# A change to a kernel

A Trainium2 kernel in raw Bass. Each change is traced through the code before it is run; then its result is given, and at the end why.

## The inputs

From the reference program:

~~~python
kernel_name = 'mk_early_fusion_d1_tok_img1024_r4_65bcc5'
~~~

The reference program's inputs, by name, type and shape:

~~~text
x: float32 [32, 1, 256, 256]
txt: float32 [32, 77, 256]
L0_attn_W_qkv: float32 [768, 256]
L0_attn_b_qkv: float32 [768]
L0_attn_W_out: float32 [256, 256]
L0_attn_b_out: float32 [256]
L0_ffn_fast_b: float32 [16, 16]
L0_ffn_w_fc: float32 [1024, 256]
L0_ffn_w_proj: float32 [256, 1024]
L0_ffn_u: float32 [1024, 16]
L0_ffn_v: float32 [16, 256]
L0_ffn_gate: float32 []
~~~

## The kernel

This version passes the check below. Parts that the changes do not touch are left out, as marked.

~~~python
from contextlib import ExitStack
import numpy as np
import concourse.bass as bass
from concourse import mybir
F32 = mybir.dt.float32
BF16 = mybir.dt.bfloat16
F32R = mybir.dt.float32r
I32 = mybir.dt.int32
U16 = mybir.dt.uint16
ALU = mybir.AluOpType
ACT = mybir.ActivationFunctionType
AX = mybir.AxisListType
B, IMG, TXT, D = 32, 256, 77, 256
S = IMG + TXT
P = 128
ROWS = [P, P, S - 2 * P]
NT = len(ROWS)
SP3 = NT * P
H, HD = 16, 16
HID, RANK = 1024, 16
NC = D // P
NM = HID // P
EPS = 1e-5
STEPS = 16
PAIRS = H // 2
GROUPS = H // 4
RING = 8
NQ = 2 * NC
SE = S + 1
Q_PARTS = [0, 0, 1, 1, 0, 2]
K_PARTS = [0, 1, 0, 1, 2, 0]
KPROD = HD * len(Q_PARTS)
KLIN = KPROD + 3 * NT
KMAX = KLIN + 3
FFN_EVEN, FFN_ODD = {}, {}
GENERAL = {
    0: [("y2", "late"), ("pv3", "prev")],
    1: [("v01", "own"), ("v2", "own"), ("otok3", "prev"), ("mt1", "own")],
    2: [("xt0", "next"), ("xt1", "next"), ("qk0", "next"), ("ont1", "prev")],
    3: [("qk1", "next"), ("proj0", "prev"), ("proj1", "prev")],
    4: [("qk2", "next")],
    5: [("pv0", "own"), ("mt2", "own")],
    6: [("x2t0", "prev"), ("x2t1", "prev"), ("otok0", "own"), ("qk3", "next")],
    7: [("ffn0", "prev"), ("ffn1", "prev")],
    8: [("ffn2", "prev"), ("ffn3", "prev")],
    9: [("pv1", "own"), ("mt3", "own")],
    10: [("otok1", "own"), ("ffn4", "prev")],
    11: [("ont0", "own"), ("ffn5", "prev")],
    12: [("ffn6", "prev"), ("ffn7", "prev")],
    13: [("pv2", "own"), ("mt0", "next")],
    14: [("otok2", "own"), ("y0", "prev")],
    15: [("y1", "prev")],
}
WEIGHTS = {0: ["low_bv"], 1: ["low01"], 2: ["low23"], 3: ["low45"], 4: ["low67"],
           6: ["w1t0"], 7: ["w1t1"], 8: ["w1t2"], 9: ["w1t3"], 11: ["scale2"],
           14: ["w2t0", "w2t1"], 15: ["w2t2", "w2t3"]}
SQUARE_STEPS = {8: 0, 9: 2, 12: 4, 13: 6}
USES = [use for s in range(STEPS) for use in GENERAL[s] + [(name, "weights") for name in WEIGHTS.get(s, ())]]
BANKS = 2
EVERY = [name for name, part in USES if part != "weights"]
ONCE = [name for name, part in USES if part == "weights"]
BANK_OF = {name: i % BANKS for names in (EVERY, ONCE) for i, name in enumerate(names)}
LOOP_FIRST, LOOP_END = 2, B - 2
UNITS = [[("max", 0, 0), ("exp", 0, 1), ("max", 1, 2)],
         [("exp", 1, 0), ("max", 2, 1), ("exp", 2, 2)]]
LEAD = 4
def parts_of(it):
    if not isinstance(it, int):
        return ("own", "prev", "late", "next", "load")
    here = (("own", 0 <= it < B), ("prev", 1 <= it <= B), ("late", 2 <= it <= B + 1), ("next", it < B - 1),
            ("load", it < B - 2), ("weights", it == 0))
    return tuple(p for p, on in here if on)
def has(part, it):
    return part in parts_of(it)
def uses_in(k, it, before=None):
    n = 0
    for name, part in USES:
        if name == before:
            break
        n += BANK_OF[name] == k and part in parts_of(it)
    return n
def bank_uses_before(name, it, back=0):
    if back and isinstance(it, int):
        return bank_uses_before(name, it - 1)
    k = BANK_OF[name]
    whole = it if isinstance(it, int) else LOOP_FIRST
    n = sum(uses_in(k, i) for i in range(-1, whole)) + uses_in(k, it, before=name)
    if isinstance(it, int):
        return n
    return (it - LOOP_FIRST) * uses_in(k, it) + n - back * uses_in(k, it)
def max_of(it, p):
    if p < PAIRS - LEAD:
        return (it, p + LEAD) if has("own", it) else None
    return (it + 1, p + LEAD - PAIRS) if has("next", it) else None
def exp_of(it, p):
    return (it, p) if has("own", it) else None
def slot_uses(it, p, second):
    if isinstance(it, int):
        if it == -1:
            return p - (PAIRS - LEAD)
        if it == B - 1 and p >= PAIRS - LEAD:
            return LEAD + 2 * PAIRS * it + 2 * (PAIRS - LEAD) + p - (PAIRS - LEAD)
    return it * (2 * PAIRS) + (LEAD + 2 * p + second)
def slot_uses_max(n, p, second):
    return slot_uses(n - 1, p + PAIRS - LEAD, second) if p < LEAD else slot_uses(n, p - LEAD, second)
def early_fusion_kernel(nc, x, txt, wqkvT, bqk, q_scale, bv, woT, bo, fast_bT, w_fc, w_proj, uT, v, gate, q_rows,
                        k_rows, out):
    ctx = ExitStack()
    with ctx:
        def sb(name, shape, dt=F32):
            return ctx.enter_context(nc.sbuf_tensor(name, shape, dt))
        def psum(name, shape):
            return ctx.enter_context(nc.psum_tensor(name, shape, F32))
        def sem(name):
            return ctx.enter_context(nc.semaphore(name))
        def pair(name, shape):
            return [sb(f"{name}_{part}", shape, F32R) for part in ("high", "low")]
        wqkv = pair("wqkv", [P, NC, 3 * D])
        wo = pair("wo", [P, NC, D])
        w1T = pair("w1T", [P, NC, HID])
        w2T = sb("w2T", [P, NM, D], F32R)
        scale2_bc = sb("scale2_bc", [P, D])
        qscale_sb = sb("qscale_sb", [P, NC])
        bqk_sb = sb("bqk_sb", [P, NQ])
        bias_bc = sb("bias_bc", [P, 2, D])
        ident = sb("ident", [P, P])
        ident_bf = sb("ident_bf", [P, P], BF16)
        diagonal = sb("diagonal", [P, 2, P], BF16)
        mhalf = sb("mhalf", [P, NT])
        imgA = sb("imgA", [P, 2, IMG + 1])
        imgB = sb("imgB", [P, 2, IMG + 1])
        edges = sb("edges", [P, 2, 2, IMG])
        h_new = sb("h_new", [P, NT, D])
        h_bias = sb("h_bias", [P, NT, D])
        h_old = sb("h_old", [P, NT, D])
        stats = sb("stats", [P, 2, NT, 6])
        moments = sb("moments", [P, 2, NT, 2])
        var_eps = sb("var_eps", [P, 2, NT])
        rstd = sb("rstd", [P, 2, NT])
        xn = sb("xn", [P, NT, D])
        xT = pair("xT", [P, NC, SP3])
        qk = sb("qk", [P, NQ, S])
        qk_parts = sb("qk_parts", [P, 3, NQ, S], BF16)
        q_aug = sb("q_aug", [KMAX, H, S], BF16)
        k_aug = sb("k_aug", [KMAX, H, S], BF16)
        row_max = sb("row_max", [P, 2, NT, 4])
        max_rest = sb("max_rest", [P, 2, NT, 4])
        max_parts = sb("max_parts", [P, 2, NT, 3, 4], BF16)
        max_rows = sb("max_rows", [12, 2, S], BF16)
        v_sb = sb("v_sb", [P, NT, H, 32])
        probsT = sb("probsT", [P, RING, NT, S])
        oT = sb("oT", [P, SP3])
        recip = sb("recip", [P, NT, 4])
        o_norm = sb("o_norm", [P, NT, D])
        o_normT = pair("o_normT", [P, NC, SP3])
        h_mid = sb("h_mid", [P, NT, D])
        x2 = sb("x2", [P, NT, D])
        x2T = pair("x2T", [P, NC, SP3])
        relu_T = sb("relu_T", [P, 4, S])
        with ExitStack() as scratch:
            def early(name, shape):
                return scratch.enter_context(nc.sbuf_tensor(name, shape, F32))
            w1_nat = early("w1_nat", [P, NM, D])
            w2_nat = early("w2_nat", [P, NC, HID])
            scale2_cols = early("scale2_cols", [P, NC, P])
            low_bv = early("low_bv", [RANK, D])
            bias_row = early("bias_row", [1, 2 * D + 1])
        act_T = pair("act_T", [P, NM, S])
        y_sb = x2
        flat = probsT[:, :, :, :].rearrange("p r t s -> p (r t s)")
        wqkv_raw = flat[:, 0:NC * 3 * D].rearrange("p (c n) -> p c n", c=NC)
        wo_raw = flat[:, NC * 3 * D:NC * 4 * D].rearrange("p (c n) -> p c n", c=NC)
        old_flat = h_old[:, :, :].rearrange("p t d -> p (t d)")
        steps_i = old_flat[:, 0:2 * P].bitcast(I32)
        steps_f = old_flat[:, 2 * P:4 * P]
        relu_flat = relu_T[:, :, :].rearrange("p a b -> p (a b)")
        ternary = relu_flat[:, 0:HID]
        low_v = relu_flat[0:RANK, HID:HID + D]
        low_bT = relu_flat[0:RANK, HID + D:HID + D + RANK]
        low_uT = [t[0:RANK, :, :].rearrange("p a b -> p (a b)")[:, 0:HID // 2] for t in (x2, h_mid)]
        gate_bc = sb("gate_bc", [P, 1])
        scale1 = sb("scale1", [P, NM])
        half1 = sb("half1", [P, 2, NM])
        scale2 = sb("scale2", [P, NC])
        half2 = sb("half2", [P, 2, NC])
        slot = [psum(f"slot{k}", [P, 2, 512]) for k in range(3)]
        bank = [psum(f"bank{k}", [P, 512]) for k in range(BANKS)]
        waits_met = sem("waits_met")
        qkv_loaded = sem("qkv_loaded")
        ffn_loaded = sem("ffn_loaded")
        rows_loaded = sem("rows_loaded")
        pool_step = sem("pool_step")
        consts_ready = sem("consts_ready")
        tables_ready = sem("tables_ready")
        rows_ready = sem("rows_ready")
        dve_step = sem("dve_step")
        w2_ready = sem("w2_ready")
        bias_scaled = sem("bias_scaled")
        scale2_ready = sem("scale2_ready")
        filled = [sem(f"bank_filled{k}") for k in range(BANKS)]
        drained = [sem(f"bank_drained{k}") for k in range(BANKS)]
        scored = [sem(f"slot_scored{k}") for k in range(3)]
        emptied = [sem(f"slot_emptied{k}") for k in range(3)]
        tokens_loaded = sem("tokens_loaded")
        edges_ready = sem("edges_ready")
# ... lines 206 to 232 left out
        def fill_wait(eng, name, it):
            n = bank_uses_before(name, it)
            if not (isinstance(n, int) and n == 0):
                eng.wait_ge(drained[BANK_OF[name]], n)
        def take_wait(eng, name, it, back=0):
            eng.wait_ge(filled[BANK_OF[name]], bank_uses_before(name, it, back) + 1)
        def wait_alone(eng, semaphore, value):
            eng.wait_ge(semaphore, value)
            if not isinstance(value, int):
                eng.sem_inc(waits_met, 1)
        def step_taken(eng, name, it, back=0):
            wait_alone(eng, drained[BANK_OF[name]], bank_uses_before(name, it, back) + 1)
        def exps_done(eng, b, g):
            wait_alone(eng, emptied[2], slot_uses(b, 2 * g + 1, 1) + 1)
        def maxima_done(eng, n, g):
            wait_alone(eng, emptied[1], slot_uses_max(n, 2 * g + 1, 1) + 1)
        def scores_done(eng, b, g):
            wait_alone(eng, scored[2], slot_uses(b, 2 * g + 1, 1) + 1)
        def rows(t):
            return ROWS[t]
        def slope(h):
            return float(np.power(np.float32(2.0), np.float32(-8.0 * h / H)))
        def iterations(eng, body):
            for it in range(-1, LOOP_FIRST):
                body(it)
            with eng.Fori(LOOP_FIRST, LOOP_END) as it:
                body(it)
            for it in range(LOOP_END, B + 2):
                body(it)
        block = ctx.enter_context(nc.Block())
        @block.sync
        def _(sp):
            sp.sem_inc(stored, 32)
            def load_tokens(n):
                img = x[n, 0]
                sp.dma_start(imgA[:, :, 0:IMG], img.rearrange("(t p) c -> p t c", p=P)).then_inc(tokens_loaded, 16)
                sp.dma_start(imgB[:, 0, 0:IMG], img[1:P + 1, :]).then_inc(tokens_loaded, 16)
                sp.dma_start(imgB[0:112, 1, 0:IMG], img[P + 1:P + 113, :]).then_inc(tokens_loaded, 16)
                sp.dma_start(imgB[112:127, 1, 0:IMG], img[P + 113:IMG, :]).then_inc(tokens_loaded, 16)
                sp.dma_start(h_new[0:TXT, 2, :], txt[n]).then_inc(tokens_loaded, 16)
            def load_weights():
# ... lines 274 to 279 left out
                sp.dma_start(wo_raw, woT.rearrange("(c p) n -> p c n", p=P)).then_inc(qkv_loaded, 16)
                sp.dma_start(q_aug[KPROD:KLIN, :, :].bitcast(U16), q_rows).then_inc(rows_loaded, 16)
                sp.dma_start(k_aug[KPROD:KMAX, :, :].bitcast(U16), k_rows).then_inc(rows_loaded, 16)
                sp.dma_start(w1_nat[:, :, :], w_fc.rearrange("(m p) d -> p m d", p=P)).then_inc(ffn_loaded, 16)
                sp.dma_start(w2_nat[:, :, :], w_proj.rearrange("(c p) m -> p c m", p=P)).then_inc(ffn_loaded, 16)
# ... lines 285 to 288 left out
            def load_aug(g, part):
                half, lo = g // 2, 64 * (g % 2)
                for aug, used, n in ((q_aug, Q_PARTS, 2 * half), (k_aug, K_PARTS, 2 * half + 1)):
                    for i in (i for i, p in enumerate(used) if p == part):
                        sp.dma_start(aug[HD * i:HD * (i + 1), 4 * g:4 * g + 4, :],
                                     qk_parts[lo:lo + 64, part, n, :]).then_inc(aug_loaded[g], 16)
            def load_max(name, g, it):
                step_taken(sp, name, it)
                sp.dma_start(q_aug[KLIN:KMAX, 4 * g:4 * g + 4, :],
                             max_rows[:, g % 2, :]).then_inc(max_loaded[g], 16)
            def body(it):
# ... lines 300 to 327 left out
                    load_tokens(it + 2)
                if has("next", it):
                    if has("own", it):
                        scores_done(sp, it, 1)
                    for part in range(3):
                        load_aug(1, part)
                if has("own", it):
                    load_max("mt3", 3, it)
                if has("next", it):
                    if has("own", it):
                        scores_done(sp, it, 2)
                    for part, ready in enumerate((high_ready, middle_ready, low_part_ready)):
                        wait_alone(sp, ready, 2 * nxt + 2)
                        load_aug(2, part)
                    load_max("mt0", 0, it)
                    if has("own", it):
                        scores_done(sp, it, 3)
                    for part in range(3):
                        load_aug(3, part)
            sp.wait_ge(consts_ready, 1)
            load_tokens(0)
            load_weights()
            iterations(sp, body)
            sp.wait_ge(stored, 32 * (B + 1))
        @block.gpsimd
        def _(pool):
            pool.memset(imgA[:, :, :], 0.0)
            pool.memset(imgB[:, :, :], 0.0)
            pool.memset(h_new[:, :, :], 0.0).then_inc(consts_ready, 1)
            pool.iota(steps_i[:, 0:P], pattern=[[1, P]], base=0, channel_multiplier=-1)
            pool.iota(steps_i[:, P:2 * P], pattern=[[-1, P]], base=0, channel_multiplier=1).then_inc(pool_step, 1)
            pool.memset(mhalf[:, :], -0.5)
            pool.memset(ident[:, :], 0.0).then_inc(pool_step, 1)
            pool.memset(oT[:, :], 1.0)
            pool.memset(row_max[:, :, :, :], 0.0)
            pool.memset(v_sb[:, :, :, HD:HD + 1], 1.0)
            pool.memset(v_sb[:, :, :, HD + 1:32], 0.0)
            pool.wait_ge(pool_step, 2)
            pool.affine_select(out=ident[:, :], in_=ident[:, :], compare_op=ALU.not_equal, fill=1.0,
                               base=0, pattern=[[-1, P]], channel_multiplier=1).then_inc(consts_ready, 1)
            def make_rstd(k, n):
                wait_alone(pool, moments_done[k], n + 1)
                pool.tensor_scalar(var_eps[:, k, :], moments[:, k, :, 1], EPS, None, ALU.add).then_inc(eps_added[k], 1)
                pool.wait_ge(eps_added[k], n + 1)
                pool.tensor_tensor(rstd[:, k, :], var_eps[:, k, :], mhalf[:, :], ALU.pow).then_inc(rstd_ready[k], 1)
            def low_squares(it, m):
                wait_alone(pool, square_high, (it - 1) * 4 + m // 2 + 1)
                pool.tensor_tensor(act_T[1][:, m:m + 2, :], relu_T[:, m % 4:m % 4 + 2, :],
                                   act_T[0][:, m:m + 2, :].bitcast(F32), ALU.subtract).then_inc(squares_ready, 1)
            def differences(n):
                wait_alone(pool, tokens_loaded, n * 80 + 80)
                pool.tensor_tensor(edges[:, 0, :, :], imgA[:, :, 0:IMG], imgB[:, :, 1:IMG + 1], ALU.subtract)
                pool.tensor_tensor(edges[:, 1, :, :], imgB[:, :, 0:IMG], imgA[:, :, 1:IMG + 1],
                                   ALU.subtract).then_inc(edges_ready, 1)
            def image_tokens(n):
                wait_alone(pool, edges_abs, n + 1)
                pool.tensor_tensor(edges[:, 0, :, :], edges[:, 0, :, :], edges[:, 1, :, :],
                                   ALU.add).then_inc(edges_sum, 1)
                wait_alone(pool, edges_sum, n + 1)
                pool.tensor_scalar(h_new[:, 0:2, :], edges[:, 0, :, :], 0.0, 1.0, ALU.max,
                                   ALU.min).then_inc(tokens_ready, 1)
            def split_maxima(n, g):
                maxima_done(pool, n, g)
                k, done = g % 2, n * (4 * GROUPS) + 4 * g
                parts = max_parts[:, k, :, :, :]
                pool.tensor_copy(parts[:, :, 0, :], row_max[:, k, :, :]).then_inc(max_step, 1)
                wait_alone(pool, max_step, done + 1)
                pool.tensor_tensor(max_rest[:, k, :, :], row_max[:, k, :, :], parts[:, :, 0, :],
                                   ALU.subtract).then_inc(max_step, 1)
                wait_alone(pool, max_step, done + 2)
# ... lines 398 to 401 left out
            def rest(nxt, half):
                wait_alone(pool, high_ready, 2 * nxt + half + 1)
                two = slice(2 * half, 2 * half + 2)
                pool.tensor_tensor(qk[:, two, :], qk[:, two, :], qk_parts[:, 0, two, :],
                                   ALU.subtract).then_inc(rest_ready, 1)
            def low_part(nxt, half):
                wait_alone(pool, middle_ready, 2 * nxt + half + 1)
                two = slice(2 * half, 2 * half + 2)
                pool.tensor_tensor(qk_parts[:, 2, two, :], qk[:, two, :], qk_parts[:, 1, two, :],
                                   ALU.subtract).then_inc(low_part_ready, 1)
            def body(it):
# ... lines 413 to 415 left out
                if has("late", it):
                    step_taken(pool, "y2", it)
                    pool.tensor_tensor(y_sb[:, :, :], y_sb[:, :, :], h_mid[:, :, :], ALU.add).then_inc(y_summed, 1)
                if has("next", it):
                    rest(nxt, 0)
# ... lines 421 to 424 left out
                if has("next", it):
# ... lines 426 to 428 left out
                    pool.tensor_tensor(h_bias[:, :, :], h_new[:, :, :],
                                       bias_bc[:, 1:2, :].to_broadcast([P, NT, D]),
                                       ALU.add).then_inc(h_bias_ready, 1)
                    rest(nxt, 1)
                if has("own", it):
# ... lines 434 to 461 left out
        def _(act):
            act.wait_ge(consts_ready, 2)
            def take(name, it, dst, rows_=P, **how):
                take_wait(act, name, it)
                k = BANK_OF[name]
                act.activation(dst, bank[k][0:rows_, 0:dst.shape[-1]], how.pop("func", ACT.Copy),
                               **how).then_inc(drained[k], 1)
            def take_high(name, it, dst, high):
                take_wait(act, name, it)
                act.activation(dst, bank[BANK_OF[name]][:, 0:SP3], ACT.Copy).then_inc(high, 1)
            def take_qk(j, it):
                take(f"qk{j}", it, qk[:, j, :], func=ACT.Identity, bias=bqk_sb[:, j:j + 1],
                     scale=qscale_sb[:, j // 2:j // 2 + 1] if j % 2 == 0 else 1.0)
            def take_maxima(name, it, g):
                take(name, it, max_rows[:, g % 2, :], rows_=12)
            def take_pv(g, it):
                name = f"pv{g}"
                take_wait(act, name, it)
                before = f"otok{(g - 1) % 4}"
                if g == 3:
                    take_wait(act, before, it, back=1)
                elif has("prev", it) or g:
                    take_wait(act, before, it)
                k = BANK_OF[name]
                act.activation(oT[:, 0:S], bank[k][:, 0:S], ACT.Copy).then_inc(drained[k], 1)
            def abs_edges(n):
                wait_alone(act, edges_ready, n + 1)
                act.activation(edges[:, :, :, :], edges[:, :, :, :], ACT.Abs).then_inc(edges_abs, 1)
            def exps(b, p, t, k, second):
                act.wait_ge(scored[k], slot_uses(b, p, second) + 1)
                for i in range(2):
                    h = 2 * p + i
                    last = act.activation(probsT[0:rows(t), h % RING, t, :], slot[k][0:rows(t), i, 0:S], ACT.Exp,
                                          scale=slope(h))
                last.then_inc(emptied[k], 1)
            def body(it):
                for s in range(STEPS):
                    p, second = s // 2, s % 2
                    for what, t, k in UNITS[second]:
                        if what == "exp" and (got := exp_of(it, p)):
                            exps(*got, t, k, second)
                    if s in SQUARE_STEPS and has("prev", it):
# ... lines 504 to 510 left out
                    for name, part in GENERAL[s]:
                        if not has(part, it):
                            continue
                        kind, n = name[:-1], int(name[-1])
                        if kind == "pv":
                            take_pv(n, it)
                        if kind == "mt":
                            take_maxima(name, it, n)
                        if kind == "xt":
                            take_high(name, it, xT[0][:, n, :], xT_high)
                        if kind == "ont":
                            take_high(name, it, o_normT[0][:, n, :], o_normT_high)
                        if kind == "x2t":
                            take_high(name, it, x2T[0][:, n, :], x2T_high)
                        if kind == "qk":
                            take_qk(n, it)
                        if kind == "ffn" and n % 2 == 0:
                            if not (isinstance(it, int) and it == 1 and n < 4):
                                wait_alone(act, squares_ready, (it - 1) * 4 + n // 2 - 1)
                            take(name, it, relu_T[:, n % 4, :], func=ACT.Relu)
            abs_edges(0)
            act.wait_ge(bias_scaled, 1)
            iterations(act, body)
        @block.vector
        def _(dve):
            steps = [0]
            def step(ins):
                steps[0] += 1
                ins.then_inc(dve_step, 1)
                dve.wait_ge(dve_step, steps[0])
            def split(parts, src, where):
                step(dve.tensor_copy(parts[0][where], src))
                return dve.tensor_tensor(parts[1][where], src, parts[0][where].bitcast(F32), ALU.subtract)
            everything = (slice(None), slice(None), slice(None))
            def tables():
                dve.wait_ge(pool_step, 1)
                step(dve.tensor_copy(steps_f, steps_i))
                dve.tensor_scalar(diagonal[:, :, :].rearrange("p a b -> p (a b)"), steps_f, 0.0, -2.0, ALU.max,
                                  ALU.mult)
                dve.wait_ge(consts_ready, 2)
                dve.tensor_copy(ident_bf[:, :], ident[:, :]).then_inc(tables_ready, 1)
            def ternary_scale(w, width, scale, half):
                step(dve.tensor_reduce(scale[:, :], w, AX.X, ALU.add, apply_absolute_value=True))
                step(dve.tensor_scalar(scale[:, :], scale[:, :], 1.0 / width, 1e-5, ALU.mult, ALU.max))
                dve.tensor_scalar(half[:, 0, :], scale[:, :], 0.5, None, ALU.mult)
                step(dve.tensor_scalar(half[:, 1, :], scale[:, :], -0.5, None, ALU.mult))
            def ternary_sign(dst, tmp, w, half, i):
                step(dve.tensor_scalar(tmp, w[:, i, :], half[:, 1, i:i + 1], None, ALU.is_lt))
                return dve.scalar_tensor_tensor(out=dst, in0=w[:, i, :], scalar=half[:, 0, i:i + 1], in1=tmp,
                                                op0=ALU.is_gt, op1=ALU.subtract)
            def ternary_fc(s):
                if s == 6:
                    dve.wait_ge(ffn_loaded, 16 * 6)
                    ternary_scale(w1_nat[:, :, :], D, scale1, half1)
                for m in {8: (0, 1), 10: (2, 3), 12: (4, 5), 14: (6, 7)}.get(s, ()):
                    tern = ternary[:, (m % 4) * D:(m % 4 + 1) * D]
                    step(ternary_sign(tern, tern, w1_nat, half1, m))
                    step(dve.tensor_tensor(tern, tern, w1_nat[:, m, :], ALU.subtract))
                    step(dve.tensor_tensor(w1_nat[:, m, :], w1_nat[:, m, :], tern, ALU.add))
            def prepare_fc(s):
                if s == 0:
                    take("low_bv", 0, lambda ps: dve.tensor_scalar(low_bv[:, :], ps[0:RANK, 0:D], gate_bc[0:RANK, :],
                                                                   None, ALU.mult))
                if 1 <= s <= NM // 2:
                    for m in (2 * s - 2, 2 * s - 1):
                        name = f"low{m - m % 2}{m - m % 2 + 1}"
                        take_wait(dve, name, 0)
                        last = dve.scalar_tensor_tensor(
                            out=w1_nat[:, m, :], in0=w1_nat[:, m, :], scalar=scale1[:, m:m + 1],
                            in1=bank[BANK_OF[name]][:, (m % 2) * D:(m % 2 + 1) * D], op0=ALU.mult, op1=ALU.add)
                        if m % 2:
                            last.then_inc(drained[BANK_OF[name]], 1)
                if 6 <= s <= 9:
                    n = s - 6
                    m = 4 * (n % 2)
                    take(f"w1t{n}", 0, lambda ps: split(
                        w1T, ps[:, :], (slice(None), n // 2, slice(m * P, (m + 4) * P))))
            def prepare_proj(s):
                if s == 10:
                    ternary_scale(w2_nat[:, :, :], HID, scale2, half2)
                    for c in range(NC):
                        last = dve.tensor_copy(scale2_cols[:, c, :], scale2[:, c:c + 1].to_broadcast([P, P]))
                    last.then_inc(scale2_ready, 1)
                if s in (12, 13):
                    step(ternary_sign(w2_nat[:, s - 12, :], ternary, w2_nat, half2, s - 12))
                if s == 13:
                    dve.sem_inc(w2_ready, 1)
                if s in (14, 15):
                    for n in (2 * (s - 14), 2 * (s - 14) + 1):
                        take(f"w2t{n}", 0, lambda ps: dve.tensor_copy(
                            w2T[:, 2 * n:2 * n + 2, :].rearrange("p m d -> p (m d)"), ps[:, :]))
                if s == 11:
                    take("scale2", 0, lambda ps: dve.tensor_copy(scale2_bc[:, :], ps[:, 0:D]))
            def take(name, it, fn):
                take_wait(dve, name, it)
                k = BANK_OF[name]
                fn(bank[k]).then_inc(drained[k], 1)
            def take_low(name, it, parts, c, high, n):
                take_wait(dve, name, it)
                wait_alone(dve, high, n)
                k = BANK_OF[name]
                dve.tensor_tensor(parts[1][:, c, :], bank[k][:, 0:SP3], parts[0][:, c, :].bitcast(F32),
                                  ALU.subtract).then_inc(drained[k], 1)
            def maxima(n, p, t, k, second):
                if p % 2 == 0 and t == 0 and not (isinstance(n, int) and n == 0 and p < 4):
                    wait_alone(dve, max_step, n * (4 * GROUPS) + (4 * (p // 2) - 4))
                wait_alone(dve, scored[k], slot_uses_max(n, p, second) + 1)
                dve.tensor_reduce(row_max[0:rows(t), (p // 2) % 2, t, 2 * (p % 2):2 * (p % 2) + 2],
                                  slot[k][0:rows(t), :, 0:S], AX.X, ALU.max).then_inc(emptied[k], 1)
            def layer_norm(k, src, n):
                for t in range(NT):
                    last = dve.bn_stats(stats[:, k, t, :], src[:, t, :])
                last.then_inc(stats_done[k], 1)
                wait_alone(dve, stats_done[k], n + 1)
                for t in range(NT):
                    last = dve.bn_aggr(moments[:, k, t, :], stats[:, k, t, :])
                last.then_inc(moments_done[k], 1)
            def normalize(k, dst, src, n, ready):
                wait_alone(dve, rstd_ready[k], n + 1)
                wait_alone(dve, moments_done[k], n + 1)
                for t in range(NT):
                    last = dve.tensor_scalar(dst[:, t, :], src[:, t, :], moments[:, k, t, 0:1],
                                             rstd[:, k, t:t + 1], ALU.subtract, ALU.mult)
                last.then_inc(ready, 1)
            def take_v(name, it, t, n):
                take(name, it, lambda ps: dve.tensor_tensor(
                    v_sb[:, t:t + n, :, 0:HD],
                    ps[:, 0:n * D].rearrange("p (t h c) -> p t h c", t=n, h=H),
                    bias_bc[:, 0, :].rearrange("p (t h c) -> p t h c", t=1, h=H).to_broadcast([P, n, H, HD]),
                    ALU.add))
            def head_outputs(b, g, it):
                name = f"otok{g}"
                take_wait(dve, name, it)
                k = BANK_OF[name]
                ps = bank[k][:, 0:SP3].rearrange("p (t j c) -> p t j c", t=NT, j=4)
                dve.reciprocal(recip[:, :, :], ps[:, :, :, HD]).then_inc(recip_ready, 1)
                wait_alone(dve, recip_ready, b * 4 + g + 1)
                dve.tensor_tensor(o_norm[:, :, 64 * g:64 * g + 64].rearrange("p t (j c) -> p t j c", j=4),
                                  ps[:, :, :, 0:HD],
                                  recip[:, :, :].rearrange("p t (j c) -> p t j c", c=1).to_broadcast([P, NT, 4, HD]),
                                  ALU.mult).then_inc(drained[k], 1)
            def take_general(name, it):
                nxt, prv = it + 1, it - 1
                kind, n = name[:-1], int(name[-1])
                if kind == "y":
                    take(name, it, lambda ps: dve.tensor_tensor(
                        y_sb[0:rows(n), n, :], ps[0:rows(n), 0:D], scale2_bc[0:rows(n), :], ALU.mult))
                if name == "v01":
                    take_v(name, it, 0, 2)
                if name == "v2":
                    take_v(name, it, 2, 1)
                if kind == "otok":
                    head_outputs(prv if n == 3 else it, n, it)
                if kind == "xt":
                    take_low(name, it, xT, n, xT_high, nxt * NC + n + 1)
                if kind == "ont":
                    take_low(name, it, o_normT, n, o_normT_high, (prv if n else it) * NC + n + 1)
                if kind == "x2t":
                    take_low(name, it, x2T, n, x2T_high, prv * NC + n + 1)
                if name == "proj0":
# ... lines 671 to 673 left out
                    take(name, it, lambda ps: dve.tensor_tensor(
                        h_mid[:, 0:2, :].rearrange("p t d -> p (t d)"), ps[:, :],
                        h_old[:, 0:2, :].rearrange("p t d -> p (t d)"), ALU.add))
                if name == "proj1":
                    take(name, it, lambda ps: dve.tensor_tensor(h_mid[:, 2, :], ps[:, 0:D], h_old[:, 2, :], ALU.add))
                if kind == "ffn" and n % 2:
                    if not (isinstance(it, int) and it == 1 and n < 4):
                        wait_alone(dve, squares_ready, (it - 1) * 4 + n // 2 - 1)
                    take(name, it, lambda ps: dve.tensor_scalar(relu_T[:, n % 4, :], ps[:, 0:S], 0.0, None, ALU.max))
            def high_part(nxt, it, half):
                for j in (2 * half, 2 * half + 1):
                    step_taken(dve, f"qk{j}", it)
                two = slice(2 * half, 2 * half + 2)
                dve.tensor_copy(qk_parts[:, 0, two, :], qk[:, two, :]).then_inc(high_ready, 1)
            def middle_part(nxt, half):
                wait_alone(dve, rest_ready, 2 * nxt + half + 1)
                two = slice(2 * half, 2 * half + 2)
                dve.tensor_copy(qk_parts[:, 1, two, :], qk[:, two, :]).then_inc(middle_ready, 1)
            def body(it):
                nxt, prv = it + 1, it - 1
                for s in range(STEPS):
                    p, second = s // 2, s % 2
                    for what, t, k in UNITS[second]:
                        if what == "max" and (got := max_of(it, p)):
                            maxima(*got, t, k, second)
                    if s == 4:
                        if has("next", it):
                            high_part(nxt, it, 0)
                        if has("prev", it):
                            step_taken(dve, "proj1", it)
                            layer_norm(1, h_mid, prv)
                    if s == 5:
                        if has("next", it):
                            middle_part(nxt, 0)
                        if has("prev", it):
                            wait_alone(dve, stored, it * 32)
                            normalize(1, x2, h_mid, prv, x2_ready)
                    for name, part in GENERAL[s]:
                        if has(part, it):
# ... lines 713 to 725 left out
                    if s == 15 and has("load", it):
                        normalize(0, xn, h_new, it + 2, xn_ready)
                    if isinstance(it, int) and it == -1:
                        ternary_fc(s)
                        if s == 5:
# ... lines 731 to 734 left out
            def split_wo():
                step(split(wo, wo_raw, everything))
            tables()
            dve.wait_ge(qkv_loaded, 16 * 7)
            dve.tensor_tensor(bqk_sb[:, 0:NQ:2], bqk_sb[:, 0:NQ:2], qscale_sb[:, :], ALU.mult).then_inc(bias_scaled, 1)
            step(split(wqkv, wqkv_raw, everything))
            dve.wait_ge(tokens_ready, 1)
            layer_norm(0, h_new, 0)
            normalize(0, xn, h_new, 0, xn_ready)
            dve.wait_ge(rows_ready, 2)
            iterations(dve, body)
        @block.tensor
        def _(pe):
# ... lines 748 to 750 left out
            def prepare_fc(s):
                if s == 0:
                    pe.wait_ge(ffn_loaded, 16 * 6)
                    fill("low_bv", 0, lambda ps: pe.matmul(ps[0:RANK, 0:D], low_bT, low_v, start=True, stop=True))
                if 1 <= s <= NM // 2:
                    if s == 1:
                        step_taken(pe, "low_bv", 0)
                    def low_rank(ps, m):
                        for i in range(2):
                            last = pe.matmul(ps[:, i * D:(i + 1) * D],
                                             low_uT[m // 4][:, ((m + i) % 4) * P:((m + i) % 4 + 1) * P], low_bv[:, :],
                                             start=True, stop=True)
                        return last
                    fill(f"low{2 * s - 2}{2 * s - 1}", 0, lambda ps: low_rank(ps, 2 * s - 2))
# ... lines 765 to 771 left out
            def prepare_proj(s):
# ... lines 773 to 777 left out
                if s == 11:
                    pe.wait_ge(scale2_ready, 1)
                    def scale_row(ps):
                        for c in range(NC):
                            last = pe.matmul(ps[:, c * P:(c + 1) * P], scale2_cols[:, c, :], ident[:, :], start=True,
                                             stop=True)
                        return last
                    fill("scale2", 0, scale_row)
            def transpose_four(ps, blocks):
                for i, src in enumerate(blocks):
                    last = pe.transpose(ps[:, i * P:(i + 1) * P], src, ident[:, :])
                return last
            def scores(it, p, second):
                for what, t, k in UNITS[second]:
                    got = max_of(it, p) if what == "max" else exp_of(it, p)
                    if not got:
                        continue
                    n, q = got
                    g, first = q // 2, q % 2 == 0 and t == 0
                    if first and what == "max":
                        wait_alone(pe, aug_loaded[g], n * 192 + 192)
                    if first and what == "exp":
                        wait_alone(pe, max_loaded[g], n * 16 + 16)
                    uses = slot_uses(it, p, second)
                    if not (isinstance(uses, int) and uses == 0):
                        wait_alone(pe, emptied[k], uses)
                    here = slice(t * P, t * P + rows(t))
                    for i in range(2):
                        h = 2 * q + i
                        if what == "max":
                            lhs, rhs = q_aug[0:KLIN, h, here], k_aug[0:KLIN, h, :]
                        else:
                            lhs, rhs = k_aug[0:KMAX, h, here], q_aug[0:KMAX, h, :]
                        pe.matmul(slot[k][0:rows(t), i, 0:S], lhs, rhs, start=True, stop=False)
                    for i in range(2):
                        last = pe.matmul(slot[k][0:rows(t), i, here], ident_bf[0:rows(t), 0:rows(t)],
                                         diagonal[0:rows(t), int(what == "exp"), 0:rows(t)], start=False, stop=True)
                    last.then_inc(scored[k], 1)
            def fill(name, it, fn):
                fill_wait(pe, name, it)
                k = BANK_OF[name]
                fn(bank[k]).then_inc(filled[k], 1)
            def times_v(b, g, it):
                exps_done(pe, b, g)
                if g == 0:
                    for v_name in ("v01", "v2"):
                        step_taken(pe, v_name, it)
                def fn(ps):
                    for u in range(NT):
                        for j in range(4):
                            h = 4 * g + j
                            last = pe.matmul(ps[32 * j:32 * j + 32, 0:S], v_sb[0:rows(u), u, h, :],
                                             probsT[0:rows(u), h % RING, u, :], start=(u == 0), stop=(u == NT - 1))
                    return last
                fill(f"pv{g}", it, fn)
            def maxima_rows(name, n, g, it):
                wait_alone(pe, max_step, n * (4 * GROUPS) + 4 * (g + 1))
                def fn(ps):
                    for t in range(NT):
                        last = pe.matmul(ps[0:12, t * P:t * P + rows(t)],
                                         max_parts[0:rows(t), g % 2, t, :, :].rearrange("p c h -> p (c h)"),
                                         ident_bf[0:rows(t), 0:rows(t)], start=True, stop=True)
                    return last
                fill(name, it, fn)
            def transpose_rows(src, c):
                def fn(ps):
                    for t in range(NT):
                        last = pe.transpose(ps[:, t * P:(t + 1) * P], src[:, t, c * P:(c + 1) * P], ident[:, :])
                    return last
                return fn
            def split_product(dst, lhs, rhs, n=NC, products=((0, 0), (0, 1), (1, 0))):
                for c in range(n):
                    for a, b in products:
                        last = pe.matmul(dst, lhs(a, c), rhs(b, c), start=(c == 0 and (a, b) == products[0]),
                                         stop=(c == n - 1 and (a, b) == products[-1]))
                return last
            def head_outputs(g, it):
                step_taken(pe, f"pv{g}", it)
                def fn(ps):
                    for t in range(NT):
                        last = pe.transpose(ps[:, t * P:(t + 1) * P], oT[:, t * P:(t + 1) * P], ident[:, :])
                    return last
                fill(f"otok{g}", it, fn)
            def v_rows(ps, tiles):
                for i, t in enumerate(tiles):
                    last = split_product(ps[:, i * D:(i + 1) * D],
                                         lambda a, c: xT[a][:, c, t * P:(t + 1) * P],
                                         lambda b, c: wqkv[b][:, c, 2 * D:3 * D])
                return last
            def proj(ps, tiles):
                for i, t in enumerate(tiles):
                    last = split_product(ps[:, i * D:(i + 1) * D],
                                         lambda a, c: o_normT[a][:, c, t * P:(t + 1) * P],
                                         lambda b, c: wo[b][:, c, :])
                return last
            def general(name, it):
                nxt, prv = it + 1, it - 1
                kind, n = name[:-1], int(name[-1])
                if kind == "pv":
                    times_v(prv if n == 3 else it, n, it)
                if kind == "mt":
                    maxima_rows(name, it if n else nxt, n, it)
                if name == "v01":
                    fill(name, it, lambda ps: v_rows(ps, (0, 1)))
# ... lines 882 to 888 left out
                if kind == "y":
                    if n == 0:
                        wait_alone(pe, squares_ready, it * (NM // 2))
                    fill(name, it, lambda ps: split_product(
                        ps[0:rows(n), 0:D], lambda a, m: act_T[a][:, m, n * P:n * P + rows(n)],
                        lambda b, m: w2T[:, m, :], n=NM, products=((0, 0), (1, 0))))
                if kind == "xt":
                    if n == 0:
                        wait_alone(pe, xn_ready, nxt + 1)
                    fill(name, it, transpose_rows(xn, n))
                if kind == "x2t":
                    if n == 0:
# ... lines 901 to 909 left out
                if kind == "proj":
                    if n == 0:
                        step_taken(pe, "ont0", it, back=1)
                        step_taken(pe, "ont1", it)
                    fill(name, it, lambda ps: proj(ps, (2,) if n else (0, 1)))
                if kind == "ffn":
                    if n == 0:
# ... lines 917 to 921 left out
            def body(it):
                for s in range(STEPS):
                    scores(it, s // 2, s % 2)
                    for name, part in GENERAL[s]:
                        if has(part, it):
                            general(name, it)
                    if has("weights", it):
                        prepare_fc(s)
                        prepare_proj(s)
            iterations(pe, body)
def kernel(**inputs):
# ... lines 933 to 937 left out
    place = np.arange(S)
    q_rows = np.zeros((KLIN - KPROD, H, S), np.float32)
    k_rows = np.zeros((KMAX - KPROD, H, S), np.float32)
    for b in range(NT):
        sign = np.where(place >= b * P, 1.0, -1.0)
# ... lines 943 to 948 left out
        k_rows[3 * b + 2] = np.where(inside, place % P, 0.0)
    k_rows[KLIN - KPROD:] = -1.0
    def bf16_bits(w):
        return (w.view(np.uint32) >> 16).astype(np.uint16)
# ... lines 953 to 970 left out
    }
    nc = bacc.Bacc("TRN2", target_bir_lowering=False, num_devices=1)
    args = [nc.dram_tensor(n, v.shape, mybir.dt.from_np(v.dtype), kind="ExternalInput").ap()
            for n, v in arrays.items()]
    out = nc.dram_tensor("out_dram", (B, S, D), F32, kind="ExternalOutput").ap()
# ... lines 976 to 978 left out
~~~

## The check

Each version is built for the chip and then run in the instruction-level simulator with its race detector on. The run must end, and the outputs must be finite and agree with the reference within bounds. A version can fail by a data race, a semaphore race, a deadlock, NaN or inf, wrong values, a read of memory that it has not written, or a refusal by the build. The simulator fills memory that was never written with NaN and refuses most reads of bytes that still belong to an earlier tile.

## Change 1, to the kernel above

~~~diff
--- before.py
+++ after.py
@@ -27,6 +27,7 @@
 RING = 8
 NQ = 2 * NC
 SE = S + 1
+BW = S + 2 * P
 Q_PARTS = [0, 0, 1, 1, 0, 2]
 K_PARTS = [0, 1, 0, 1, 2, 0]
 KPROD = HD * len(Q_PARTS)
@@ -125,7 +126,9 @@
         bias_bc = sb("bias_bc", [P, 2, D])
         ident = sb("ident", [P, P])
         ident_bf = sb("ident_bf", [P, P], BF16)
-        diagonal = sb("diagonal", [P, 2, P], BF16)
+        diagonal = sb("diagonal", [P, P], BF16)
+        dist = sb("dist", [P, BW])
+        biased = sb("biased", [P, 2, S])
         mhalf = sb("mhalf", [P, NT])
         imgA = sb("imgA", [P, 2, IMG + 1])
         imgB = sb("imgB", [P, 2, IMG + 1])
@@ -171,8 +174,8 @@
         wqkv_raw = flat[:, 0:NC * 3 * D].rearrange("p (c n) -> p c n", c=NC)
         wo_raw = flat[:, NC * 3 * D:NC * 4 * D].rearrange("p (c n) -> p c n", c=NC)
         old_flat = h_old[:, :, :].rearrange("p t d -> p (t d)")
-        steps_i = old_flat[:, 0:2 * P].bitcast(I32)
-        steps_f = old_flat[:, 2 * P:4 * P]
+        steps_i = old_flat[:, 0:BW].bitcast(I32)
+        steps_f = h_mid[:, :, :].rearrange("p t d -> p (t d)")[:, 0:BW]
         relu_flat = relu_T[:, :, :].rearrange("p a b -> p (a b)")
         ternary = relu_flat[:, 0:HID]
         low_v = relu_flat[0:RANK, HID:HID + D]
@@ -354,8 +357,7 @@
             pool.memset(imgA[:, :, :], 0.0)
             pool.memset(imgB[:, :, :], 0.0)
             pool.memset(h_new[:, :, :], 0.0).then_inc(consts_ready, 1)
-            pool.iota(steps_i[:, 0:P], pattern=[[1, P]], base=0, channel_multiplier=-1)
-            pool.iota(steps_i[:, P:2 * P], pattern=[[-1, P]], base=0, channel_multiplier=1).then_inc(pool_step, 1)
+            pool.iota(steps_i, pattern=[[1, BW]], base=-2 * P, channel_multiplier=-1).then_inc(pool_step, 1)
             pool.memset(mhalf[:, :], -0.5)
             pool.memset(ident[:, :], 0.0).then_inc(pool_step, 1)
             pool.memset(oT[:, :], 1.0)
@@ -545,8 +547,9 @@
             def tables():
                 dve.wait_ge(pool_step, 1)
                 step(dve.tensor_copy(steps_f, steps_i))
-                dve.tensor_scalar(diagonal[:, :, :].rearrange("p a b -> p (a b)"), steps_f, 0.0, -2.0, ALU.max,
-                                  ALU.mult)
+                dve.tensor_scalar(diagonal[:, :], steps_f[:, 2 * P:3 * P], 0.0, 2.0, ALU.min, ALU.mult)
+                step(dve.tensor_scalar(dist[:, :], steps_f, -1.0, None, ALU.mult))
+                step(dve.tensor_tensor(dist[:, :], steps_f, dist[:, :], ALU.min))
                 dve.wait_ge(consts_ready, 2)
                 dve.tensor_copy(ident_bf[:, :], ident[:, :]).then_inc(tables_ready, 1)
             def ternary_scale(w, width, scale, half):
@@ -615,8 +618,12 @@
                 if p % 2 == 0 and t == 0 and not (isinstance(n, int) and n == 0 and p < 4):
                     wait_alone(dve, max_step, n * (4 * GROUPS) + (4 * (p // 2) - 4))
                 wait_alone(dve, scored[k], slot_uses_max(n, p, second) + 1)
-                dve.tensor_reduce(row_max[0:rows(t), (p // 2) % 2, t, 2 * (p % 2):2 * (p % 2) + 2],
-                                  slot[k][0:rows(t), :, 0:S], AX.X, ALU.max).then_inc(emptied[k], 1)
+                for i in range(2):
+                    at = 2 * (p % 2) + i
+                    last = dve.tensor_tensor_reduce(biased[0:rows(t), i, :], slot[k][0:rows(t), i, 0:S],
+                                                    dist[0:rows(t), (2 - t) * P:(2 - t) * P + S], 1.0, -3.0e38, ALU.add,
+                                                    ALU.max, row_max[0:rows(t), (p // 2) % 2, t, at:at + 1])
+                last.then_inc(emptied[k], 1)
             def layer_norm(k, src, n):
                 for t in range(NT):
                     last = dve.bn_stats(stats[:, k, t, :], src[:, t, :])
@@ -805,13 +812,13 @@
                     for i in range(2):
                         h = 2 * q + i
                         if what == "max":
-                            lhs, rhs = q_aug[0:KLIN, h, here], k_aug[0:KLIN, h, :]
+                            lhs, rhs = q_aug[0:KPROD, h, here], k_aug[0:KPROD, h, :]
                         else:
                             lhs, rhs = k_aug[0:KMAX, h, here], q_aug[0:KMAX, h, :]
-                        pe.matmul(slot[k][0:rows(t), i, 0:S], lhs, rhs, start=True, stop=False)
-                    for i in range(2):
+                        last = pe.matmul(slot[k][0:rows(t), i, 0:S], lhs, rhs, start=True, stop=(what == "max"))
+                    for i in range(2 if what == "exp" else 0):
                         last = pe.matmul(slot[k][0:rows(t), i, here], ident_bf[0:rows(t), 0:rows(t)],
-                                         diagonal[0:rows(t), int(what == "exp"), 0:rows(t)], start=False, stop=True)
+                                         diagonal[0:rows(t), 0:rows(t)], start=False, stop=True)
                     last.then_inc(scored[k], 1)
             def fill(name, it, fn):
                 fill_wait(pe, name, it)
~~~

### Trace

1. The hunks in order.
 - Constant `BW = S + 2 * P` = 333 + 256 = 589.
 - `diagonal` shrinks to [P, P] bf16. New `dist` is [P, 589] fp32 and new `biased` is [P, 2, 333] fp32.
 - `steps_i` becomes `old_flat[:, 0:589]` in `h_old`. `steps_f` moves from `h_old` columns 256:512 to `h_mid` columns 0:589.
 - Pool: one iota over `steps_i` replaces two, still with one increment of `pool_step`.
 - `tables()`: new `diagonal` formula, and two stepped instructions build `dist`.
 - `maxima`: two `tensor_tensor_reduce` per unit replace one `tensor_reduce`. They write `biased` and `row_max`; the second increments `emptied[k]`.
 - `scores`: the max product contracts `0:KPROD` rows, stops at once and has no diagonal matmul. The exp path keeps the diagonal.

2. Space. Growth is 2356 (`dist`) + 2664 (`biased`) - 256 (`diagonal`) = 4764 bytes per partition.
 - Weights: 12288 + 4096 + 16384 + 8192 = 40960. Constants up to `mhalf`, as before the change: 4388, giving 45348. Images and edges: 8208, giving 53556. Three h tiles: 9216, giving 62772. Statistics: 240. `xn` and `xT`: 9216, giving 72228.
 - `qk` and `qk_parts`: 13320, giving 85548. `q_aug` and `k_aug`: 21312, giving 106860. Maxima tiles: 1668. `v_sb`: 6144, giving 114672. `probsT`: 31968, giving 146640. `oT` to `relu_T`: 28416, giving 175056. `act_T` at 21312 covers the 20484 bytes of scratch, giving 196368. Small tiles: 124.
 - The total is 196492, and 201256 after the change. The Trainium skill's SBUF page leaves about 208 KiB = 212992 bytes usable, so the printed allocations fit by more than 11 KB.

3. Table arithmetic. The iota gives column c, partition p the value c - 256 - p. Row tile t reads columns `(2 - t) * P` onward, so column j holds j - (t*128 + p), which is key minus query. For t = 0 the slice is 256:589, exactly the end; for t = 2 it is 0:333. `dist` = min(v, -v) = -|j - i|. `steps_f[:, 2P:3P]` is j - p, and 2*min(j - p, 0) equals -2*max(p - j, 0), which is the old exp half (old iota p - j, max with 0, times -2). The values agree as long as `steps_f` holds what the copy wrote.

4. Does the max path keep the same score? The old one had products, linear rows and diagonal, which together stand for -|i - j|. The new one has `q_aug[0:KPROD]` products plus `dist` in fp32. `slope(h)` is applied only in the exp activation, so both are in the same unit. A matmul with `start=True, stop=True` needs no second one, and `last` in the max case is the matmul for i = 1, which carries `scored[k]`. Matmuls complete in program order, so i = 0 is covered. Closed.

5. The new reduce operands. One input is PSUM (`slot[k]`) and one is SBUF (`dist`), so there is no second PSUM tensor. Both outputs are SBUF fp32. For p = 0 the targets are columns 0 and 1 of `row_max`, for p = 1 columns 2 and 3: the same four columns as before. The `max_step` wait still precedes both instructions.

6. `emptied[k]` is incremented once per unit by the second reduce, so `slot_uses` counts are unchanged. The first reduce read `slot[k]` at i = 0 earlier on the same strict FIFO. `biased` is written again by every unit, only by VectorE, and nobody reads it. For n = 0, t = 0 the writes go to i = 0 and i = 1, disjoint; the next unit overwrites them with only VectorE's queue order between the two writes. No consumer depends on it.

7. Who else holds the bytes of `steps_f`? The line `low_uT = [t[0:RANK, :, :].rearrange("p a b -> p (a b)")[:, 0:HID // 2] for t in (x2, h_mid)]` puts `low_uT[1]` at `h_mid` partitions 0:16, columns 0:512. The new `steps_f` covers partitions 0:128, columns 0:589, so it contains all of `low_uT[1]`. The old `steps_f`, in `h_old`, did not meet it.

8. When is `low_uT[1]` written? PE reads it as a stationary operand in `low_rank` after `pe.wait_ge(ffn_loaded, 16 * 6)`. Two `ffn_loaded` increments are printed (`w1_nat`, `w2_nat`), so four remain, and the unloaded operands are `low_v`, `low_bT`, `low_uT[0]` and `low_uT[1]`. The four left-out lines at the end of `load_weights` have room for just these. Their text is not visible, but the count of six matches, with no spare line evident for a wait. The matching count for `qkv_loaded` (7 = `wo_raw` plus six left-out lines) supports the same reading.

9. What orders that DMA against VectorE?
 - SP: `sp.wait_ge(consts_ready, 1)`, `load_tokens(0)`, `load_weights()`. `consts_ready` reaches 1 at Pool's `h_new` memset, before the iota.
 - VectorE: `dve.wait_ge(pool_step, 1)`, then `step(dve.tensor_copy(steps_f, steps_i))`, the `diagonal` read, and two `dist` reads.
 - The only common ancestor is the Pool memset. SP is given no printed wait on `dve_step`, `pool_step` or `tables_ready` before the loads, and VectorE waits on `qkv_loaded` only after `tables()`. The copy's write and the DMA's write to `h_mid[0:16, 0:512]` are unordered, and so are the DMA's write and the three later reads.

10. Consequences by timing. If the DMA lands between the copy and the reads, rows 0:16 of `dist` and `diagonal` hold weights. If it lands before the copy, the low-rank product takes step numbers as uT. Late landing gives right values by luck, but the ordering is still missing. PE's `ffn_loaded` wait does not cover VectorE's write either.

11. Remaining places. `steps_i` in `h_old` is 589 of 768 columns; the iota is read by the copy after `pool_step`. `dist` is read by VectorE after stepped writes. `ident_bf` and `diagonal` still precede `tables_ready` on the VectorE queue, with stepped instructions between. No wait was removed, and no cycle appears.

12. Weighing. Arithmetic, slots, semaphore counts and space close. The fault is the aliasing of `steps_f` with `low_uT[1]` in `h_mid`: an SP DMA and VectorE touch the same bytes with nothing between them. It occurs at start-up and does not depend on a particular schedule for a race detector, while wrong values would need an unlucky landing. The forecast is a data race. The residual doubt is the unseen lines of `load_weights`.

Verdict before the run: it fails with a data race (chance of passing: 5 in 100).

### Result

The version failed with a data race.

~~~text
RaceCondition: Single-core race (core 0)
WRITE(h_mid) without proper synchronization with prior op READ(h_mid) which is DVE instruction #4, but this WRITE is only synchronized with DVE instructions through #0. The current op is SDMA packets on HWDGE queue of SP (qSPDynamicHW) engines 0,1,2,3,4,5,6,7,8,9,10,11,12,13,14,15 (#17 on engine 0).
Prior Instruction I-1845 : DVE TensorTensor wait:S[dve_step]>=2 out=[dt.float32@dist_set:[[589, 128], [1, 589]]] in=[dt.float32@h_mid_set:[[768, 128], [1, 589]], dt.float32@dist_set:[[589, 128], [1, 589]]] op=AluOpType.min  update:S[dve_step]++1
Current Instruction I-71 :  SP DMACopy out=[dt.float32@h_mid_set:[[768, 16], [1, 512]]] in=[dt.float32@uT_dram_set+512:[[1024, 16], [1, 512]]] queue=qSPDynamicHW mode=Copy oob_is_err=True cce_op=AluOpType.bypass single_packet=False ant_dge_precooked=True  update:S[ffn_loaded]+=16
~~~

## Why change 1 failed

Another version passed the same check. Against the failing version:

~~~diff
--- before.py
+++ after.py
@@ -128,7 +128,7 @@
         ident_bf = sb("ident_bf", [P, P], BF16)
         diagonal = sb("diagonal", [P, P], BF16)
         dist = sb("dist", [P, BW])
-        biased = sb("biased", [P, 2, S])
+        biased = sb("biased", [P, NT, 2, S])
         mhalf = sb("mhalf", [P, NT])
         imgA = sb("imgA", [P, 2, IMG + 1])
         imgB = sb("imgB", [P, 2, IMG + 1])
@@ -175,7 +175,7 @@
         wo_raw = flat[:, NC * 3 * D:NC * 4 * D].rearrange("p (c n) -> p c n", c=NC)
         old_flat = h_old[:, :, :].rearrange("p t d -> p (t d)")
         steps_i = old_flat[:, 0:BW].bitcast(I32)
-        steps_f = h_mid[:, :, :].rearrange("p t d -> p (t d)")[:, 0:BW]
+        steps_f = xn[:, :, :].rearrange("p t d -> p (t d)")[:, 0:BW]
         relu_flat = relu_T[:, :, :].rearrange("p a b -> p (a b)")
         ternary = relu_flat[:, 0:HID]
         low_v = relu_flat[0:RANK, HID:HID + D]
@@ -620,7 +620,7 @@
                 wait_alone(dve, scored[k], slot_uses_max(n, p, second) + 1)
                 for i in range(2):
                     at = 2 * (p % 2) + i
-                    last = dve.tensor_tensor_reduce(biased[0:rows(t), i, :], slot[k][0:rows(t), i, 0:S],
+                    last = dve.tensor_tensor_reduce(biased[0:rows(t), t, i, :], slot[k][0:rows(t), i, 0:S],
                                                     dist[0:rows(t), (2 - t) * P:(2 - t) * P + S], 1.0, -3.0e38, ALU.add,
                                                     ALU.max, row_max[0:rows(t), (p // 2) % 2, t, at:at + 1])
                 last.then_inc(emptied[k], 1)
~~~

The change put `steps_f` in `h_mid` columns 0:589. `low_uT` already places its second half in `h_mid`, partitions 0:16, columns 0:512. The message names that load as I-71, an SP copy from `uT_dram_set+512` that raises `ffn_loaded`. SP starts it after `sp.wait_ge(consts_ready, 1)`, `load_tokens(0)` and the earlier loads. VectorE in `tables()` waits only for `pool_step`, writes `steps_f`, then reads it for `diagonal` and twice for `dist`. The named read is the last of these, I-1845, the `ALU.min`, VectorE's fourth instruction. The DMA is synchronized with VectorE only through #0. The `dve_step` waits order VectorE with itself, not with SP.

The deciding rule, that engines run independently and only semaphores order them, comes from the Trainium skill's architecture page; the message applies it.

The `uT` load into `h_mid` also stands in the first passing kernel. There `steps_f` was `old_flat[:, 2 * P:4 * P]` in `h_old`, so no table met the load. The repair moves `steps_f` to `xn`, whose printed later writer is VectorE's own `normalize`, behind the `dve_step` waits. That cures the race. The `biased` hunks do not touch it.

A chip could be harmed: an early DMA is overwritten by step numbers, and one landing between copy and reads corrupts the tables (not run).

The trace in hindsight. The forecast was right. Steps 7 to 9 decided it: the `steps_f` and `low_uT[1]` overlap, then the missing order between SP and VectorE. The byte total of 201256 recounts, as do the slice 256:589 and the six loads on `ffn_loaded`. Steps 8 and 9 rested on left-out lines of `load_weights`; I-71 settles that doubt, showing the `uT` copy into 16 partitions and 512 columns with `ffn_loaded` raised and no VectorE progress behind it. The message does not test step 6, which orders the overwrites of `biased` by VectorE's queue alone; the passing version gives each tile `t` its own part but still reuses it for later pairs.

To carry over. When a set-up table moves into a borrowed buffer, list every other alias of that buffer, start-up DMA destinations included, and find the semaphore that orders each such DMA against the table's writes and reads.
